# A change to a kernel

A Trainium2 kernel in raw Bass. Each change is traced through the code before it is run; then its result is given, and at the end why.

## The inputs

From the reference program:

~~~python
kernel_name = 'mk_cond_seq_d2_seqx_r2_ed7e4c'
~~~

The reference program's inputs, by name, type and shape:

~~~text
x: float32 [128, 128, 1024]
itok_B_1_2: int32 [128]
L0_cond_W_down: float32 [3, 1024, 512]
L0_cond_b_down: float32 [3, 512]
L0_cond_W_up: float32 [3, 512, 1024]
L0_cond_b_up: float32 [3, 1024]
L0_cond_gamma: float32 [3, 1024]
L0_cond_beta: float32 [3, 1024]
L1_cond_W_down: float32 [3, 1024, 512]
L1_cond_b_down: float32 [3, 512]
L1_cond_W_up: float32 [3, 512, 1024]
L1_cond_b_up: float32 [3, 1024]
L1_cond_ln_w: float32 [3, 1024]
L1_cond_ln_b: float32 [3, 1024]
~~~

## The kernel

This version passes the check below.

~~~python
import concourse.bass as bass
import numpy as np
from concourse import mybir
from contextlib import ExitStack
NB = 128
H = 1024
K = 512
NU = 2 * NB
XB = 4
QB = 4
OB = 2
EPS = 1e-5
class Unit:
    def __init__(self, c, j=None, m=4):
        self.c, self.j, self.m = c, j, m
    def __add__(self, d):
        return Unit(self.c + d, self.j, self.m)
    def exists(self):
        return self.j is not None or 0 <= self.c < NU
    def value(self):
        return self.c if self.j is None else self.j * self.m + self.c
    def slot(self, n):
        return self.c % n
    def lap(self, n):
        k = self.c // n + 1
        return 16 * k if self.j is None else self.j * (16 * self.m // n) + 16 * k
def routed_adapters(nc, x, itok, Wd, bd, Wu, bu, ga, be, out):
    fp32 = mybir.dt.float32
    fp32r = mybir.dt.float32r
    i32 = mybir.dt.int32
    ALU = mybir.AluOpType
    ACT = mybir.ActivationFunctionType
    ctx = ExitStack()
    with ctx:
        def sb(name, shape, dt=fp32):
            return ctx.enter_context(nc.sbuf_tensor(name, shape, dt))
        def pb(name, shape):
            return ctx.enter_context(nc.psum_tensor(name, shape, fp32))
        def sem(name):
            return ctx.enter_context(nc.semaphore(name))
        wdh = sb("wdh", [128, 8, K], fp32r)
        wdl = sb("wdl", [128, 8, K], fp32r)
        wuh = sb("wuh", [128, 4, H], fp32r)
        wul = sb("wul", [128, 4, H], fp32r)
        rwd = sb("rwd", [128, 8, K])
        rwu = sb("rwu", [128, 4, H])
        rbd = sb("rbd", [128, K])
        rbu = sb("rbu", [128, H])
        rgb = sb("rgb", [128, 2, H])
        cbd = sb("cbd", [128, K])
        cbu = sb("cbu", [128, H])
        cgb = sb("cgb", [128, 2, H])
        xt = sb("xt", [128, XB, H])
        xq = sb("xq", [128, QB, 4, 256])
        xh = sb("xh", [128, 2, H], fp32r)
        xl = sb("xl", [128, 2, H], fp32r)
        hb = sb("hb", [128, K])
        hg = sb("hg", [128, 2, K])
        hq = sb("hq", [128, 2, 4, 128])
        hh = sb("hh", [128, K], fp32r)
        hl = sb("hl", [128, K], fp32r)
        y = sb("y", [128, H])
        ot = sb("ot", [128, OB, H])
        ysum = sb("ysum", [128, 2])
        nmean = sb("nmean", [128, 2])
        ssq = sb("ssq", [128, 2])
        var = sb("var", [128, 2])
        rstd = sb("rstd", [128, 2])
        mhalf = sb("mhalf", [128, 1])
        htok = nc.dram_tensor("htok", [2, 128, K], fp32).ap()
        heps = sb("heps", [128, 1])
        ones = sb("ones", [128, 1])
        it = sb("it", [128, NB + 1], i32)
        io = sb("io", [128, NB + 1], i32)
        rf, tf, kf = (ot[:, 0, (NB + 1) * n:(NB + 1) * (n + 1)] for n in range(3))
        less, oneh = (ot[:, 1, NB * n:NB * (n + 1)] for n in range(2))
        jf = sb("jf", [128, 1])
        pos = sb("pos", [128, 1])
        c_ord = sb("c_ord", [1, NU], i32)
        c_q = sb("c_q", [1, NU], i32)
        c_new = sb("c_new", [1, NU], i32)
        pD = pb("pD", [128, K])
        pU = pb("pU", [128, H])
        sq = pb("sq", [128, H])
        xT = pb("xT", [128, H])
        hT = pb("hT", [128, K])
        pC = hT
        s_it = sem("s_it")
        s_io = sem("s_io")
        s_id = sem("s_id")
        s_p = sem("s_p")
        s_oh = sem("s_oh")
        s_pc = sem("s_pc")
        s_ctl = sem("s_ctl")
        s_rd = [sem(f"s_rd{g}") for g in range(2)]
        s_ru = [sem(f"s_ru{g}") for g in range(2)]
        s_rbd = sem("s_rbd")
        s_rbu = sem("s_rbu")
        s_rgb = sem("s_rgb")
        f_wd = sem("f_wd")
        f_wu = sem("f_wu")
        f_bd = sem("f_bd")
        f_gb = sem("f_gb")
        f_bu = sem("f_bu")
        s_wdh = sem("s_wdh")
        s_wuh = sem("s_wuh")
        s_x = [sem(f"s_x{k}") for k in range(XB)]
        s_st = [sem(f"s_st{k}") for k in range(OB)]
        s_r = sem("s_r")
        s_cb = sem("s_cb")
        s_xq = [sem(f"s_xq{k}") for k in range(QB)]
        s_T = sem("s_T")
        s_D = sem("s_D")
        s_U = sem("s_U")
        s_hs = [sem(f"s_hs{k}") for k in range(2)]
        s_hq = [sem(f"s_hq{k}") for k in range(2)]
        s_H = sem("s_H")
        s_xh = sem("s_xh")
        s_xl = sem("s_xl")
        s_hb = sem("s_hb")
        s_hg = sem("s_hg")
        s_hh = sem("s_hh")
        s_hl = sem("s_hl")
        s_y = sem("s_y")
        s_nm = sem("s_nm")
        s_sq = sem("s_sq")
        s_var = sem("s_var")
        s_rs = sem("s_rs")
        s_n = sem("s_n")
        s_o = sem("s_o")
        s_cd = sem("s_cd")
        s_cg = sem("s_cg")
        def done(eng, s, u):
            if u.exists():
                eng.wait_ge(s, u.value() + 1)
        def steps(eng, body):
            for c in range(4):
                body(Unit(c))
            with eng.Fori(0, NU // 4 - 2) as j:
                for m in range(4):
                    body(Unit(4 + m, j))
            for c in range(NU - 4, NU + 2):
                body(Unit(c))
        def new_phase(eng, u):
            return eng.value_load(c_new[0:1, bass.ds(u.value(), 1)], min_val=0, max_val=1)
        class Phases:
            def __init__(self, eng, name):
                self.eng = eng
                self.reg = eng.alloc_register(name)
                eng.reg_mov(self.reg, 0)
            def next(self):
                before = self.eng.snap(self.reg)
                self.eng.reg_add(self.reg, self.reg, 1)
                return before
        block = ctx.enter_context(nc.Block())
        @block.sync
        def _(eng):
            eng.dma_start(it[:, 0:NB], itok.rearrange("(a n) -> a n", a=1).broadcast_to([128, NB])).then_inc(s_it, 16)
            eng.dma_start(it[:, NB:NB + 1], itok.rearrange("(n a) -> n a", a=1)).then_inc(s_it, 16)
            eng.wait_ge(s_ctl, 1)
            pd = Phases(eng, "sp_pd")
            pu = Phases(eng, "sp_pu")
            def load_down(u):
                q = eng.value_load(c_q[0:1, bass.ds(u.value(), 1)], min_val=0, max_val=5)
                c = pd.next()
                row = bass.ds(q, 1)
                eng.wait_ge(f_bd, c + 1)
                eng.dma_start(rbd[:, :], bd[row, :].broadcast_to([128, K])).then_inc(s_rbd, 16)
                eng.wait_ge(f_wd, c + 1)
                for g in range(2):
                    for a in range(4):
                        eng.dma_start(rwd[32 * a:32 * a + 32, 4 * g:4 * g + 4, :],
                                      Wd[row, 256 * a + 128 * g:256 * a + 128 * g + 128, :]
                                      .rearrange("a (k i) n -> (a i) k n", i=32)).then_inc(s_rd[g], 16)
                eng.wait_ge(f_bu, c + 1)
                eng.dma_start(rbu[:, :], bu[row, :].broadcast_to([128, H])).then_inc(s_rbu, 16)
            def load_up(u):
                q = eng.value_load(c_q[0:1, bass.ds(u.value(), 1)], min_val=0, max_val=5)
                c = pu.next()
                row = bass.ds(q, 1)
                eng.wait_ge(f_wu, c + 1)
                for g in range(2):
                    for a in range(4):
                        eng.dma_start(rwu[32 * a:32 * a + 32, 2 * g:2 * g + 2, :],
                                      Wu[row, 128 * a + 64 * g:128 * a + 64 * g + 64, :]
                                      .rearrange("a (k i) n -> (a i) k n", i=32)).then_inc(s_ru[g], 16)
                eng.wait_ge(f_gb, c + 1)
                eng.dma_start(rgb[:, 0, :], ga[row, :].broadcast_to([128, H])).then_inc(s_rgb, 16)
                eng.dma_start(rgb[:, 1, :], be[row, :].broadcast_to([128, H])).then_inc(s_rgb, 16)
            def load_q(u, src):
                o = eng.value_load(c_ord[0:1, bass.ds(u.value(), 1)], min_val=0, max_val=NB - 1)
                k = u.slot(QB)
                done(eng, s_T, u + -QB)
                for a in range(4):
                    eng.dma_start(xq[32 * a:32 * a + 32, k, :, :],
                                  src[bass.ds(o, 1), :, 256 * a:256 * a + 256]
                                  .rearrange("a (b j) n -> (a j) b n", j=32)).then_inc(s_xq[k], 16)
            def load_t(u, src):
                o = eng.value_load(c_ord[0:1, bass.ds(u.value(), 1)], min_val=0, max_val=NB - 1)
                k = u.slot(XB)
                done(eng, s_y, u + -XB)
                eng.dma_start(xt[:, k, :], src[bass.ds(o, 1), :, :].rearrange("a p n -> (a p) n"))\
                   .then_inc(s_x[k], 16)
            def maybe_up(u):
                if u.j is None and u.c == 0:
                    load_up(u)
                elif u.exists():
                    with eng.If(new_phase(eng, u) == 1):
                        load_up(u)
            def load(u, src, before):
                t = u + -2
                load_q(u, src)
                if t.exists():
                    load_t(t, before)
                if u.j is None and u.c == 0:
                    load_down(u)
                else:
                    with eng.If(new_phase(eng, u) == 1):
                        load_down(u)
                maybe_up(u + -2)
            for c in range(8):
                load(Unit(c), x, x)
            with eng.Fori(0, NB // 4 - 2) as j:
                for m in range(4):
                    load(Unit(8 + m, j), x, x)
            for c in range(NB, NB + 4):
                eng.wait_ge(s_st[c % OB], Unit(c - NB).lap(OB))
                load(Unit(c), out, x if c < NB + 2 else out)
            with eng.Fori(0, NB // 4 - 1) as j:
                for m in range(4):
                    eng.wait_ge(s_st[m % OB], Unit(4 + m, j).lap(OB))
                    load(Unit(NB + 4 + m, j), out, out)
            for c in range(NU - 2, NU):
                load_t(Unit(c), out)
                maybe_up(Unit(c))
        @block.gpsimd
        def _(eng):
            eng.iota(io[:, 0:NB], pattern=[[1, NB]], base=0, channel_multiplier=0).then_inc(s_io, 1)
            eng.iota(io[:, NB:NB + 1], pattern=[[1, 1]], base=0, channel_multiplier=1).then_inc(s_io, 1)
            eng.memset(mhalf[:, :], -0.5).then_inc(s_id, 1)
            eng.memset(heps[:, :], H * EPS).then_inc(s_id, 1)
            eng.memset(ones[:, :], 1.0).then_inc(s_id, 1)
            eng.wait_ge(s_id, 3)
            eng.sem_inc(f_bu, 1)
            eng.wait_ge(s_ctl, 1)
            phases = Phases(eng, "pl_ph")
            def take_bu(u, c):
                done(eng, s_r, u + -1)
                eng.wait_ge(s_rbu, c * 16 + 16)
                eng.tensor_tensor(cbu[:, :], rbu[:, :], ones[:, 0:1].broadcast_to([128, H]), ALU.mult).then_inc(f_bu, 1)
            def residual(u):
                if u.j is None and u.c == 0:
                    take_bu(u, phases.next())
                else:
                    with eng.If(new_phase(eng, u) == 1):
                        take_bu(u, phases.next())
                eng.drain().then_inc(s_cb, 1)
                done(eng, s_cb, u)
                eng.wait_ge(s_x[u.slot(XB)], u.lap(XB))
                done(eng, s_hb, u)
                eng.tensor_tensor(xt[:, u.slot(XB), :], xt[:, u.slot(XB), :], cbu[:, :], ALU.add).then_inc(s_r, 1)
            def body(i):
                if i.exists():
                    residual(i)
                v = i + -2
                if v.exists():
                    k = v.slot(2)
                    done(eng, s_sq, v)
                    eng.tensor_tensor(var[:, k:k + 1], ssq[:, k:k + 1], heps[:, :], ALU.add).then_inc(s_var, 1)
                    done(eng, s_var, v)
                    eng.tensor_tensor(rstd[:, k:k + 1], var[:, k:k + 1], mhalf[:, :], ALU.pow).then_inc(s_rs, 1)
            steps(eng, body)
        @block.tensor
        def _(eng):
            eng.wait_ge(s_oh, 2)
            eng.matmul(pC[0:1, 0:NB], jf[:, :], oneh[:, :], start=True, stop=True)
            eng.matmul(pC[0:1, NB:NU], rf[:, NB:NB + 1], oneh[:, :], start=True, stop=True).then_inc(s_pc, 1)
            def body(i):
                if i.exists():
                    done(eng, s_xh, i)
                    done(eng, s_xl, i)
                    n = 0
                    b = i.slot(2)
                    for k in range(8):
                        for a, w in ((xh, wdh), (xh, wdl), (xl, wdh)):
                            last = eng.matmul(pD[:, :], a[:, b, 128 * k:128 * k + 128], w[:, k, :],
                                              start=(n == 0), stop=(n == 23))
                            n += 1
                    last.then_inc(s_D, 1)
                v = i + -2
                if v.exists():
                    done(eng, s_hh, v)
                    done(eng, s_hl, v)
                    for m in range(2):
                        n = 0
                        for k in range(4):
                            for a, w in ((hh, wuh), (hh, wul), (hl, wuh)):
                                last = eng.matmul(pU[:, K * m:K * m + K], a[:, 128 * k:128 * k + 128],
                                                  w[:, k, K * m:K * m + K], start=(n == 0), stop=(n == 11))
                                n += 1
                    last.then_inc(s_U, 1)
            steps(eng, body)
        @block.scalar
        def _(eng):
            eng.wait_ge(s_ctl, 1)
            pd = Phases(eng, "ac_pd")
            pu = Phases(eng, "ac_pu")
            def take_wd(i):
                c = pd.next()
                done(eng, s_D, i + -1)
                for g in range(4):
                    eng.wait_ge(s_rd[g // 2], c * 64 + 64)
                    eng.activation(wdh[:, 2 * g:2 * g + 2, :], rwd[:, 2 * g:2 * g + 2, :], ACT.Copy)\
                       .then_inc(s_wdh, 1)
            def take_wu(i):
                c = pu.next()
                done(eng, s_U, i + -1)
                for g in range(4):
                    eng.wait_ge(s_ru[g // 2], c * 64 + 64)
                    eng.activation(wuh[:, g:g + 1, :], rwu[:, g:g + 1, :], ACT.Copy).then_inc(s_wuh, 1)
            def split_x(u):
                if u.j is None and u.c == 0:
                    take_wd(u)
                else:
                    with eng.If(new_phase(eng, u) == 1):
                        take_wd(u)
                done(eng, s_T, u)
                done(eng, s_D, u + -2)
                eng.activation(xh[:, u.slot(2), :], xT[:, :], ACT.Copy).then_inc(s_xh, 1)
            def take_wu_and_split_h(p):
                if p.j is None and p.c == 0:
                    take_wu(p)
                else:
                    with eng.If(new_phase(eng, p) == 1):
                        take_wu(p)
                done(eng, s_H, p)
                done(eng, s_U, p + -1)
                eng.activation(hh[:, :], hT[:, :], ACT.Copy)\
                   .then_inc(s_hh, 1)
            def body(i):
                if i.j is None and i.c == 0:
                    split_x(i)
                if i.j is not None or i.c + 1 < NU:
                    split_x(i + 1)
                h = i.slot(2)
                if i.exists():
                    done(eng, s_hb, i)
                    if (i + -2).exists():
                        eng.wait_ge(s_hs[h], (i + -2).lap(2))
                    eng.activation(hg[:, h, :], hb[:, :], ACT.Gelu).then_inc(s_hg, 1)
                    if (i + -2).exists():
                        eng.wait_ge(s_hq[h], (i + -2).lap(2) * 4)
                    done(eng, s_hg, i)
                    eng.dma_start(htok[h, :, :], hg[:, h, :]).then_inc(s_hs[h], 16)
                p = i + -1
                if p.exists():
                    take_wu_and_split_h(p)
                v = i + -2
                if v.exists():
                    k = v.slot(2)
                    done(eng, s_nm, v)
                    done(eng, s_rs, v + -2)
                    eng.activation(sq[:, :], y[:, :], ACT.Square, bias=nmean[:, k:k + 1],
                                   accum_out=ssq[:, k:k + 1]).then_inc(s_sq, 1)
                if i.exists():
                    eng.wait_ge(s_hs[h], i.lap(2))
                    done(eng, s_H, i + -2)
                    for a in range(4):
                        eng.dma_start(hq[32 * a:32 * a + 32, h, :, :],
                                      htok[h, :, 128 * a:128 * a + 128].rearrange("(b j) n -> j b n", j=32))\
                           .then_inc(s_hq[h], 16)
                w = i + -3
                if w.exists():
                    store(w)
                if i.j is None and i.c == NU + 1:
                    store(i + -2)
            def store(w):
                o = eng.value_load(c_ord[0:1, bass.ds(w.value(), 1)], min_val=0, max_val=NB - 1)
                done(eng, s_o, w)
                eng.dma_start(out[bass.ds(o, 1), :, :].rearrange("a p n -> (a p) n"), ot[:, w.slot(OB), :])\
                   .then_inc(s_st[w.slot(OB)], 16)
            steps(eng, body)
            for k in range(OB):
                eng.wait_ge(s_st[k], 16 * NU // OB)
        @block.vector
        def _(eng):
            chain = [0]
            def link(ins):
                chain[0] += 1
                ins.then_inc(s_p, 1)
                eng.wait_ge(s_p, chain[0])
            eng.wait_ge(s_it, 32)
            eng.wait_ge(s_io, 2)
            eng.tensor_copy(jf[:, :], io[:, NB:NB + 1]).then_inc(s_oh, 1)
            link(eng.tensor_scalar(tf[:, :], it[:, :], 0.0, 3.0, ALU.is_lt, ALU.mult))
            link(eng.tensor_tensor(tf[:, :], tf[:, :], it[:, :], ALU.add))
            link(eng.tensor_scalar(rf[:, :], tf[:, :], 0.0, 2.0, ALU.max, ALU.min))
            link(eng.scalar_tensor_tensor(out=kf[:, :], in0=rf[:, :], scalar=float(NB), in1=io[:, :],
                                          op0=ALU.mult, op1=ALU.add))
            link(eng.tensor_scalar(less[:, :], kf[:, 0:NB], kf[:, NB:NB + 1], None, ALU.is_lt))
            link(eng.reduce_sum(pos[:, :], less[:, :], mybir.AxisListType.X))
            eng.tensor_scalar(oneh[:, :], io[:, 0:NB], pos[:, 0:1], None, ALU.is_equal).then_inc(s_oh, 1)
            eng.wait_ge(s_pc, 1)
            eng.tensor_copy(c_ord[:, 0:NB], pC[0:1, 0:NB])
            eng.tensor_copy(c_ord[:, NB:NU], pC[0:1, 0:NB])
            eng.tensor_copy(c_q[:, 0:NB], pC[0:1, NB:NU])
            eng.memset(c_new[:, 0:1], 1)
            link(eng.tensor_scalar(c_q[:, NB:NU], pC[0:1, NB:NU], 3.0, None, ALU.add))
            eng.tensor_tensor(c_new[:, 1:NU], c_q[:, 1:NU], c_q[:, 0:NU - 1], ALU.not_equal).then_inc(s_ctl, 1)
            for s in (f_wd, f_wu, f_bd, f_gb):
                eng.sem_inc(s, 1)
            eng.wait_ge(s_ctl, 1)
            pd = Phases(eng, "ve_pd")
            pu = Phases(eng, "ve_pu")
            pg = Phases(eng, "ve_pg")
            def take_wd(i):
                c = pd.next()
                done(eng, s_D, i + -1)
                for g in range(4):
                    eng.wait_ge(s_wdh, c * 4 + (g + 1))
                    s = slice(2 * g, 2 * g + 2)
                    last = eng.tensor_tensor(wdl[:, s, :], rwd[:, s, :], wdh[:, s, :].bitcast(fp32), ALU.subtract)
                last.then_inc(f_wd, 1)
                done(eng, s_hb, i + -1)
                eng.wait_ge(s_rbd, c * 16 + 16)
                eng.tensor_copy(cbd[:, :], rbd[:, :]).then_inc(f_bd, 1)
            def take_wu(i):
                c = pu.next()
                done(eng, s_U, i + -1)
                for g in range(4):
                    eng.wait_ge(s_wuh, c * 4 + (g + 1))
                    s = slice(g, g + 1)
                    last = eng.tensor_tensor(wul[:, s, :], rwu[:, s, :], wuh[:, s, :].bitcast(fp32), ALU.subtract)
                last.then_inc(f_wu, 1)
            def take_gb():
                c = pg.next()
                eng.wait_ge(s_rgb, c * 32 + 32)
                eng.tensor_scalar(cgb[:, 0, :], rgb[:, 0, :], float(H) ** 0.5, None, ALU.mult)
                eng.tensor_copy(cgb[:, 1, :], rgb[:, 1, :]).then_inc(f_gb, 1)
            def transpose_x(u):
                k = u.slot(QB)
                eng.wait_ge(s_xq[k], u.lap(QB) * 4)
                done(eng, s_xl, u + -1)
                eng.transpose(xT[:, :].rearrange("p (k b j) -> p k b j", b=4, j=32), xq[:, k, :, :].rearrange("p b (k i) -> p k b i", i=32)).then_inc(s_T, 1)
            def split_x(u):
                if u.j is None and u.c == 0:
                    take_wd(u)
                else:
                    with eng.If(new_phase(eng, u) == 1):
                        take_wd(u)
                done(eng, s_xh, u)
                done(eng, s_D, u + -2)
                k = u.slot(2)
                eng.tensor_tensor(xl[:, k, :], xT[:, :],
                                  xh[:, k, :].bitcast(fp32), ALU.subtract).then_inc(s_xl, 1)
            def body(i):
                if i.j is None and i.c == 0:
                    transpose_x(i)
                    split_x(i)
                    transpose_x(i + 1)
                if i.exists():
                    done(eng, s_D, i)
                    done(eng, s_xl, i)
                    done(eng, s_hg, i + -1)
                    eng.tensor_tensor(hb[:, :], pD[:, :], cbd[:, :], ALU.add).then_inc(s_hb, 1)
                if i.j is not None or i.c + 1 < NU:
                    split_x(i + 1)
                p = i + -1
                v = i + -2
                k = v.slot(2)
                if p.exists():
                    h = p.slot(2)
                    eng.wait_ge(s_hq[h], p.lap(2) * 4)
                    done(eng, s_hl, p + -1)
                    eng.transpose(hT[:, :].rearrange("p (k b j) -> p k b j", b=4, j=32), hq[:, h, :, :].rearrange("p b (k i) -> p k b i", i=32))\
                       .then_inc(s_H, 1)
                if i.j is not None or i.c + 2 < NU:
                    transpose_x(i + 2)
                if v.exists():
                    done(eng, s_U, v)
                    done(eng, s_r, v)
                    eng.scalar_tensor_tensor(out=y[:, :], in0=pU[:, :], scalar=1.0, in1=xt[:, v.slot(XB), :],
                                             op0=ALU.mult, op1=ALU.add, accum_out=ysum[:, k:k + 1]).then_inc(s_y, 1)
                    done(eng, s_y, v)
                    eng.tensor_scalar(nmean[:, k:k + 1], ysum[:, k:k + 1], -1.0 / H, None, ALU.mult)\
                       .then_inc(s_nm, 1)
                if p.exists():
                    if p.j is None and p.c == 0:
                        new = None
                        take_wu(p)
                    else:
                        new = new_phase(eng, p)
                        with eng.If(new == 1):
                            take_wu(p)
                    done(eng, s_hh, p)
                    eng.tensor_tensor(hl[:, :], hT[:, :],
                                      hh[:, :].bitcast(fp32), ALU.subtract).then_inc(s_hl, 1)
                if v.exists():
                    o = v.slot(OB)
                    if (v + -OB).exists():
                        eng.wait_ge(s_st[o], (v + -OB).lap(OB))
                    done(eng, s_nm, v)
                    eng.scalar_tensor_tensor(out=ot[:, o, :], in0=y[:, :], scalar=nmean[:, k:k + 1],
                                             in1=cgb[:, 0, :], op0=ALU.add, op1=ALU.mult).then_inc(s_n, 1)
                    done(eng, s_rs, v)
                    done(eng, s_n, v)
                    eng.scalar_tensor_tensor(out=ot[:, o, :], in0=ot[:, o, :], scalar=rstd[:, k:k + 1],
                                             in1=cgb[:, 1, :], op0=ALU.mult, op1=ALU.add).then_inc(s_o, 1)
                if p.exists():
                    if p.j is None and p.c == 0:
                        take_gb()
                    else:
                        with eng.If(new == 1):
                            done(eng, s_o, p + -1)
                            take_gb()
            steps(eng, body)
_OUT = ((NB, 128, H), "float32")
def kernel(x, itok_B_1_2, L0_cond_W_down, L0_cond_b_down, L0_cond_W_up, L0_cond_b_up, L0_cond_gamma, L0_cond_beta,
           L1_cond_W_down, L1_cond_b_down, L1_cond_W_up, L1_cond_b_up, L1_cond_ln_w, L1_cond_ln_b):
    import concourse.bacc as bacc
    from concourse.bass_utils import run_bass_kernel_spmd
    given = {
        "x": x,
        "itok": itok_B_1_2,
        "Wd": np.concatenate([L0_cond_W_down, L1_cond_W_down]),
        "bd": np.concatenate([L0_cond_b_down, L1_cond_b_down]),
        "Wu": np.concatenate([L0_cond_W_up, L1_cond_W_up]),
        "bu": np.concatenate([L0_cond_b_up, L1_cond_b_up]),
        "ga": np.concatenate([L0_cond_gamma, L1_cond_ln_w]),
        "be": np.concatenate([L0_cond_beta, L1_cond_ln_b]),
    }
    nc = bacc.Bacc("TRN2", target_bir_lowering=False, num_devices=1)
    arrays, args = {}, []
    for name, a in given.items():
        a = np.ascontiguousarray(a)
        arrays[f"in_{name}"] = a
        args.append(nc.dram_tensor(f"in_{name}", a.shape, mybir.dt.from_np(a.dtype), kind="ExternalInput").ap())
    out = nc.dram_tensor("out_0", _OUT[0], mybir.dt.from_np(np.dtype(_OUT[1])), kind="ExternalOutput").ap()
    routed_adapters(nc, *args, out)
    r = run_bass_kernel_spmd(nc, [arrays], core_ids=[0])
    return r.results[0]["out_0"]
~~~

## The check

Each version is built for the chip and then run in the instruction-level simulator with its race detector on. The run must end, and the outputs must be finite and agree with the reference within bounds. A version can fail by a data race, a semaphore race, a deadlock, NaN or inf, wrong values, a read of memory that it has not written, or a refusal by the build. The simulator fills memory that was never written with NaN and refuses most reads of bytes that still belong to an earlier tile.

## Change 1, to the kernel above

~~~diff
--- before.py
+++ after.py
@@ -103,6 +103,7 @@
         f_gb = sem("f_gb")
         f_bu = sem("f_bu")
         s_wdh = sem("s_wdh")
+        s_wdl = sem("s_wdl")
         s_wuh = sem("s_wuh")
         s_x = [sem(f"s_x{k}") for k in range(XB)]
         s_st = [sem(f"s_st{k}") for k in range(OB)]
@@ -133,6 +134,11 @@
         def done(eng, s, u):
             if u.exists():
                 eng.wait_ge(s, u.value() + 1)
+        def product(eng, s, u, g=3):
+            if u.exists():
+                eng.wait_ge(s, 4 * u.c + g + 1 if u.j is None else u.j * (4 * u.m) + (4 * u.c + g + 1))
+        def up_part(g):
+            return slice(2 * (g % 2), 2 * (g % 2) + 2), slice(K * (g // 2), K * (g // 2) + K)
         def steps(eng, body):
             for c in range(4):
                 body(Unit(c))
@@ -282,11 +288,15 @@
                     n = 0
                     b = i.slot(2)
                     for k in range(8):
+                        if i.j is None and i.c == 0 and k % 2 == 0:
+                            eng.wait_ge(s_wdh, k // 2 + 1)
+                            eng.wait_ge(s_wdl, k // 2 + 1)
                         for a, w in ((xh, wdh), (xh, wdl), (xl, wdh)):
                             last = eng.matmul(pD[:, :], a[:, b, 128 * k:128 * k + 128], w[:, k, :],
                                               start=(n == 0), stop=(n == 23))
                             n += 1
-                    last.then_inc(s_D, 1)
+                        if k % 2 == 1:
+                            last.then_inc(s_D, 1)
                 v = i + -2
                 if v.exists():
                     done(eng, s_hh, v)
@@ -298,7 +308,8 @@
                                 last = eng.matmul(pU[:, K * m:K * m + K], a[:, 128 * k:128 * k + 128],
                                                   w[:, k, K * m:K * m + K], start=(n == 0), stop=(n == 11))
                                 n += 1
-                    last.then_inc(s_U, 1)
+                            if k % 2 == 1:
+                                last.then_inc(s_U, 1)
             steps(eng, body)
         @block.scalar
         def _(eng):
@@ -307,26 +318,28 @@
             pu = Phases(eng, "ac_pu")
             def take_wd(i):
                 c = pd.next()
-                done(eng, s_D, i + -1)
                 for g in range(4):
+                    product(eng, s_D, i + -1, g)
                     eng.wait_ge(s_rd[g // 2], c * 64 + 64)
                     eng.activation(wdh[:, 2 * g:2 * g + 2, :], rwd[:, 2 * g:2 * g + 2, :], ACT.Copy)\
                        .then_inc(s_wdh, 1)
             def take_wu(i):
                 c = pu.next()
-                done(eng, s_U, i + -1)
                 for g in range(4):
-                    eng.wait_ge(s_ru[g // 2], c * 64 + 64)
-                    eng.activation(wuh[:, g:g + 1, :], rwu[:, g:g + 1, :], ACT.Copy).then_inc(s_wuh, 1)
+                    kk, nn = up_part(g)
+                    product(eng, s_U, i + -1, g)
+                    eng.wait_ge(s_ru[g % 2], c * 64 + 64)
+                    eng.activation(wuh[:, kk, nn], rwu[:, kk, nn], ACT.Copy).then_inc(s_wuh, 1)
             def split_x(u):
-                if u.j is None and u.c == 0:
-                    take_wd(u)
-                else:
+                first = u.j is None and u.c == 0
+                if not first:
                     with eng.If(new_phase(eng, u) == 1):
                         take_wd(u)
                 done(eng, s_T, u)
-                done(eng, s_D, u + -2)
+                product(eng, s_D, u + -2)
                 eng.activation(xh[:, u.slot(2), :], xT[:, :], ACT.Copy).then_inc(s_xh, 1)
+                if first:
+                    take_wd(u)
             def take_wu_and_split_h(p):
                 if p.j is None and p.c == 0:
                     take_wu(p)
@@ -334,7 +347,7 @@
                     with eng.If(new_phase(eng, p) == 1):
                         take_wu(p)
                 done(eng, s_H, p)
-                done(eng, s_U, p + -1)
+                product(eng, s_U, p + -1)
                 eng.activation(hh[:, :], hT[:, :], ACT.Copy)\
                    .then_inc(s_hh, 1)
             def body(i):
@@ -412,26 +425,33 @@
             eng.wait_ge(s_ctl, 1)
             pd = Phases(eng, "ve_pd")
             pu = Phases(eng, "ve_pu")
+            pbd = Phases(eng, "ve_pb")
+            pv = Phases(eng, "ve_pv")
             pg = Phases(eng, "ve_pg")
             def take_wd(i):
                 c = pd.next()
-                done(eng, s_D, i + -1)
                 for g in range(4):
+                    product(eng, s_D, i + -1, g)
                     eng.wait_ge(s_wdh, c * 4 + (g + 1))
                     s = slice(2 * g, 2 * g + 2)
-                    last = eng.tensor_tensor(wdl[:, s, :], rwd[:, s, :], wdh[:, s, :].bitcast(fp32), ALU.subtract)
-                last.then_inc(f_wd, 1)
+                    eng.tensor_tensor(wdl[:, s, :], rwd[:, s, :], wdh[:, s, :].bitcast(fp32), ALU.subtract)\
+                       .then_inc(s_wdl, 1)
+                eng.wait_ge(s_wdl, c * 4 + 4)
+                eng.sem_inc(f_wd, 1)
+            def take_bd(i):
+                c = pbd.next()
                 done(eng, s_hb, i + -1)
                 eng.wait_ge(s_rbd, c * 16 + 16)
                 eng.tensor_copy(cbd[:, :], rbd[:, :]).then_inc(f_bd, 1)
-            def take_wu(i):
-                c = pu.next()
-                done(eng, s_U, i + -1)
-                for g in range(4):
+            def take_wu_parts(i, c, parts):
+                for g in parts:
+                    kk, nn = up_part(g)
+                    product(eng, s_U, i + -1, g)
                     eng.wait_ge(s_wuh, c * 4 + (g + 1))
-                    s = slice(g, g + 1)
-                    last = eng.tensor_tensor(wul[:, s, :], rwu[:, s, :], wuh[:, s, :].bitcast(fp32), ALU.subtract)
-                last.then_inc(f_wu, 1)
+                    last = eng.tensor_tensor(wul[:, kk, nn], rwu[:, kk, nn], wuh[:, kk, nn].bitcast(fp32),
+                                             ALU.subtract)
+                if g == 3:
+                    last.then_inc(f_wu, 1)
             def take_gb():
                 c = pg.next()
                 eng.wait_ge(s_rgb, c * 32 + 32)
@@ -443,13 +463,8 @@
                 done(eng, s_xl, u + -1)
                 eng.transpose(xT[:, :].rearrange("p (k b j) -> p k b j", b=4, j=32), xq[:, k, :, :].rearrange("p b (k i) -> p k b i", i=32)).then_inc(s_T, 1)
             def split_x(u):
-                if u.j is None and u.c == 0:
-                    take_wd(u)
-                else:
-                    with eng.If(new_phase(eng, u) == 1):
-                        take_wd(u)
                 done(eng, s_xh, u)
-                done(eng, s_D, u + -2)
+                product(eng, s_D, u + -2)
                 k = u.slot(2)
                 eng.tensor_tensor(xl[:, k, :], xT[:, :],
                                   xh[:, k, :].bitcast(fp32), ALU.subtract).then_inc(s_xl, 1)
@@ -457,14 +472,22 @@
                 if i.j is None and i.c == 0:
                     transpose_x(i)
                     split_x(i)
+                    take_wd(i)
+                    take_bd(i)
                     transpose_x(i + 1)
+                new = None
+                if i.j is not None or 0 <= i.c < NU - 1:
+                    new = new_phase(eng, i + 1)
+                    with eng.If(new == 1):
+                        take_wd(i + 1)
                 if i.exists():
-                    done(eng, s_D, i)
-                    done(eng, s_xl, i)
+                    product(eng, s_D, i)
                     done(eng, s_hg, i + -1)
                     eng.tensor_tensor(hb[:, :], pD[:, :], cbd[:, :], ALU.add).then_inc(s_hb, 1)
-                if i.j is not None or i.c + 1 < NU:
+                if new is not None:
                     split_x(i + 1)
+                    with eng.If(new == 1):
+                        take_bd(i + 1)
                 p = i + -1
                 v = i + -2
                 k = v.slot(2)
@@ -476,8 +499,13 @@
                        .then_inc(s_H, 1)
                 if i.j is not None or i.c + 2 < NU:
                     transpose_x(i + 2)
+                newp = None
+                if p.exists() and (p.j is not None or p.c > 0):
+                    newp = new_phase(eng, p)
+                    with eng.If(newp == 1):
+                        take_wu_parts(p, pu.next(), (0, 1))
                 if v.exists():
-                    done(eng, s_U, v)
+                    product(eng, s_U, v)
                     done(eng, s_r, v)
                     eng.scalar_tensor_tensor(out=y[:, :], in0=pU[:, :], scalar=1.0, in1=xt[:, v.slot(XB), :],
                                              op0=ALU.mult, op1=ALU.add, accum_out=ysum[:, k:k + 1]).then_inc(s_y, 1)
@@ -485,13 +513,12 @@
                     eng.tensor_scalar(nmean[:, k:k + 1], ysum[:, k:k + 1], -1.0 / H, None, ALU.mult)\
                        .then_inc(s_nm, 1)
                 if p.exists():
-                    if p.j is None and p.c == 0:
-                        new = None
-                        take_wu(p)
+                    if newp is None:
+                        pu.next()
+                        take_wu_parts(p, pv.next(), (0, 1, 2, 3))
                     else:
-                        new = new_phase(eng, p)
-                        with eng.If(new == 1):
-                            take_wu(p)
+                        with eng.If(newp == 1):
+                            take_wu_parts(p, pv.next(), (2, 3))
                     done(eng, s_hh, p)
                     eng.tensor_tensor(hl[:, :], hT[:, :],
                                       hh[:, :].bitcast(fp32), ALU.subtract).then_inc(s_hl, 1)
@@ -510,7 +537,7 @@
                     if p.j is None and p.c == 0:
                         take_gb()
                     else:
-                        with eng.If(new == 1):
+                        with eng.If(newp == 1):
                             done(eng, s_o, p + -1)
                             take_gb()
             steps(eng, body)
~~~

### Trace

1. Hunks in order.
 - New semaphore `s_wdl`.
 - New `product` (waits on a fourfold count) and `up_part(g)` (k and n slices of the up weights).
 - PE down product: waits on `s_wdh`, `s_wdl` for unit 0; `s_D` now rises by 4 per unit.
 - PE up product: `s_U` rises by 4 per unit.
 - Scalar `take_wd`, `take_wu`: waits per part, and `wuh` cut by `up_part`. `split_x(0)` writes `xh` before `take_wd`.
 - `hh` wait uses `product`.
 - Vector: registers `ve_pb`, `ve_pv`; `take_wd` increments `s_wdl`, then `sem_inc(f_wd)`; `take_bd` (the `cbd` copy) is separate; `take_wu_parts`.
 - Vector `split_x` loses `take_wd` and waits `product(s_D, u-2)`.
 - Vector body: `take_wd(i+1)` before `hb(i)`, `done(eng, s_xl, i)` removed, `take_bd(i+1)` after `split_x(i+1)`.
 - Vector body: parts 0,1 before `y`, parts 2,3 after; `newp` guards `take_gb`.

2. Counts. In PE body, `if k % 2 == 1: last.then_inc(s_D, 1)` fires at k=1,3,5,7, so unit c, part g reaches 4c+g+1. `product` gives 4c+g+1 for a static unit and j*16+4c+g+1 for m=4. Unit 6 (j=0, c=6): g=3 gives 28, which is 4*6+4. With `i + -1` at c=4: 16 = 4*3+4. Every former `done` on `s_D` or `s_U` is now a `product`: scalar `split_x`, `take_wd`, `take_wu`, `hh`; vector `take_wd`, `split_x`, `hb`, `take_wu_parts`, `y`. No stale one-per-unit wait is left.

3. Does `up_part` match the PE order? PE runs m outer and k inner, so increments come after (m0,k0-1), (m0,k2-3), (m1,k0-1), (m1,k2-3). `up_part`: g=0 is k0-1, n 0-511; g=1 is k2-3, n 0-511; g=2 is k0-1, n 512-1023; g=3 is the rest. They match. The load fills `rwu[.., 2*g:2*g+2, :]` on `s_ru[g]`, and the scalar waits on `s_ru[g % 2]`, which is the same k half. `f_wu` rises only at g==3.

4. Unit 0 weights. The scalar writes `xh(0)`, then `wdh`. The Vector writes `xl(0)` after `s_xh`, then `wdl` after `s_wdh`. PE waits on both per pair of k, values 1..4. Who fills `wdl` before PE reads it in later units? `take_wd(i + 1)` precedes `split_x(i + 1)` on the Vector queue, and PE waits on `s_xl`. That closes it, as `take_wd` before `xh` does on the scalar side.

5. Overwrites of weights. Could scalar phase c+1 overwrite `wdh` while the Vector still subtracts phase c? The scalar waits for `s_rd`, whose loads wait on `f_wd`, and `f_wd` follows `eng.wait_ge(s_wdl, c * 4 + 4)`. PE's reads are covered by `product(eng, s_D, i + -1, g)` on both engines. The sequencer `sem_inc` is sound because of that wait. For `wul` the same holds through `product(s_U, ...)` and `f_wu`.

6. Deadlock at a middle trip i with new phases at i and i+1. Vector `take_wd(i+1)` waits D(i), which needs `xh(i)`, `xl(i)` from body(i-1), and PE's U(i-3), whose `hl(i-3)` was made in body(i-2). It also waits on `s_wdh` from scalar body(i), whose predecessors need `s_H(i-2)`, `s_nm(i-3)`, `hb(i-1)`, all in Vector body(i-1). The load for i+1 needs `f_bd`, `f_wd` of the phase at i, also in body(i-1). Parts 0,1 of p=i-1 wait U(i-2), which needs `hl(i-2)` from body(i-1), and `s_wuh`, issued by the scalar after `hb(i)`; that add precedes. `maybe_up(i-1)` needs `f_wu`, `f_gb` of an earlier phase, released by body(i-1). No cycle.

7. Phase registers. Vector `pu` and `pv` both advance once per phase: unit 0 calls `pu.next()` and `pv.next()`, later units call each in its own `If`. `pbd` advances with `take_bd`. First trip c=0, next c=1: consistent. At i=NU-1, `new` is None and no read passes index NU-1.

8. `pD` reuse. D(i+1) waits on `s_xl(i+1)`, whose subtraction follows `hb(i)` on the Vector queue. Closed. `pU`: U(i-1) waits on `hl(i-1)`, queued after `y(i-2)`. Closed.

9. Now `cbd`. Earlier, the copy into `cbd` stood before `xl(u)`, and `hb(u)` was preceded by `done(eng, s_xl, i)`, so a completion of a later Vector instruction proved that the copy had landed. Now the copy follows `xl`, and that wait is gone. What orders `eng.tensor_copy(cbd[:, :], rbd[:, :])` before `hb(...)`, which reads `cbd[:, :]`? The Trainium skill (VectorE page) states that the drain does not make a same-engine read-after-write safe and that a semaphore is needed, though one intervening Vector op also removed the stale read when measured.

10. Middle trip i>=2: `take_bd(i+1)` is followed by `y(i-2)` and `done(eng, s_y, v)`. That wait covers a later Vector instruction, so the copy precedes `hb(i+1)`. For i=1: after `take_bd(2)` comes the H(0) transpose, then `done(eng, s_hh, p)`, and `hh(0)` waited `s_H(0)`. Ordered.

11. First trip: the Vector issues transpose(0), xl(0), wdl parts, wait `s_wdl`>=4, the `cbd` copy (incrementing `f_bd`), transpose(1) (incrementing `s_T`), then possibly `take_wd(1)`, then `hb(0)`. The waits after the copy are `s_xq[1]`, `s_xl`>=1 and `s_D`>=4. `s_xl`=1 comes from before the copy. `s_D`=4 needs `xh(0)`, `xl(0)`, `wdh`, `wdl`, all before the copy. `f_bd` is waited on only by the load queue for a second phase. `s_T`=2 is consumed by the scalar for `xh(1)`, feeding D(1), not D(0).

12. Could `take_wd(1)` order it? Only if unit 1 begins a new phase; then its `s_wdl` wait follows the copy. Otherwise no semaphore path runs from the copy to `hb(0)`. Were unit 1 new, `take_bd(1)` in body(0) would be equally bare: transpose(2) waits `s_xl`=2, set before it, and D(1) depends on nothing later. So one bare pair exists either way. The transpose(1) in between makes stale silicon data less likely, but it is no wait.

13. Ranking. Counts, slices, deadlock and weight ownership hold. The one fault is the unordered write and read of `cbd` at the start, present on every schedule. The kernel's own style (`link`, `done(eng, s_n, v)`) waits on such same-engine pairs. The forecast is a data race on `cbd`; the doubt is whether the detector counts the intervening transpose as order.

Verdict before the run: it fails with a data race (chance of passing: 27 in 100).

### Result

The version failed with a data race.

~~~text
RaceCondition: Single-core race (core 0)
READ(cbd) without proper synchronization with prior op WRITE(cbd) which is DVE instruction #21, but this READ is only synchronized with DVE instructions through #20.
Prior Instruction I-6654 : DVE TensorCopy wait:S[s_rbd]>=R[DVE_tmp_6651] out=[dt.float32@cbd_set:[[512, 128], [1, 512]]] in=[dt.float32@rbd_set:[[512, 128], [1, 512]]]  update:S[f_bd]++1
Current Instruction I-6699 : DVE TensorTensor wait:S[s_D]>=4 out=[dt.float32@hb_set:[[512, 128], [1, 512]]] in=[dt.float32@pD_set:[[512, 128], [1, 512]], dt.float32@cbd_set:[[512, 128], [1, 512]]] op=AluOpType.add  update:S[s_hb]++1
~~~

## Trying a fix

Steps 9, 11 and 12 found this: I-6654, DVE #21, writes `cbd`, while I-6699 waits only for `s_D` at 4 and is synchronized through #20. The repair must wait for the copy; placed in `take_bd`, it also covers step 12's unit 1.

~~~diff
--- before.py
+++ after.py
@@ -444,4 +444,5 @@
                 eng.wait_ge(s_rbd, c * 16 + 16)
                 eng.tensor_copy(cbd[:, :], rbd[:, :]).then_inc(f_bd, 1)
+                eng.wait_ge(f_bd, c + 2)
             def take_wu_parts(i, c, parts):
                 for g in parts:
~~~

The Vector queue starts `f_bd` at 1 and copy c raises it to c + 2, so the new wait holds until exactly that copy has landed, in every phase. Only that queue increments `f_bd`, and the copy's own waits precede it, so no deadlock or semaphore race is added. The remaining risk is a second fault elsewhere in the change that this race hid; the counts recounted from the code make that unlikely. Chance of passing: 87 in 100.

The patched version passed the check.

The run confirms that the Vector engine's own wait on `f_bd` orders the copy before `hb(0)`; the patched version was not run on a chip. It cures the fault and keeps the change's new order. It gives up issuing Vector work behind that copy until it lands, in every phase, though step 10 shows later units already ordered. Whether unit 1's pair was exercised, the pass does not show.

## Why change 1 failed

The rule comes from the message and from the Trainium skill's Vector engine page: queue order and the drain do not secure a same-engine read after write. In the kernel before the change, the copy stood before `xl(u)`, and `done(eng, s_xl, i)` before `hb` covered it; the change gave up both.

Chip harm is unclear: the page measured that one intervening Vector op removes the stale read, and `transpose_x(1)` intervenes (not run on a chip).

The trace in hindsight. Step 11 decided it. The result settles step 13's doubt: an intervening transpose does not count as order for the detector.

Step 12 is false in "So one bare pair exists either way": if units 1 and 2 both begin phases, the `s_wdl` waits of `take_wd(1)` and `take_wd(2)` cover `take_bd(0)` and `take_bd(1)`. Step 13's "present on every schedule" therefore holds only for routings that leave unit 1 or unit 2 without a new phase.

The second place, `take_bd(1)` before `hb(1)`, is not named by the message. The patched version does not have it, because the wait stands inside `take_bd` and so follows each copy.

When a Vector write is moved behind the instruction whose semaphore its Vector reader awaited, or that wait is deleted, recheck for every unit, the first ones included, that some awaited increment comes from, or is ordered after, the completion of the write or of a later Vector compute instruction, or that an explicit drain stands between the write and the read.
